# A change to a kernel

A Trainium2 kernel in raw Bass. Each change is traced through the code before it is run; then its result is given, and at the end why.

## The inputs

From the reference program:

~~~python
kernel_name = 'mk_conv_seq_d1_conv_nhwc256_r2_4ada1e'
~~~

The reference program's inputs, by name, type and shape:

~~~text
x: float32 [16, 32, 32, 128]
L0_conv_ln_gamma: float32 [128]
L0_conv_ln_beta: float32 [128]
L0_conv_mlp_w1: float32 [32, 4]
L0_conv_mlp_b1: float32 [32]
L0_conv_mlp_w2: float32 [4, 32]
L0_conv_mlp_b2: float32 [4]
L0_conv_in_w: float32 [256, 128]
L0_conv_in_b: float32 [256]
L0_conv_gru_wih_f: float32 [384, 256]
L0_conv_gru_whh_f: float32 [384, 128]
L0_conv_gru_bih_f: float32 [384]
L0_conv_gru_bhh_f: float32 [384]
L0_conv_gru_wih_b: float32 [384, 256]
L0_conv_gru_whh_b: float32 [384, 128]
L0_conv_gru_bih_b: float32 [384]
L0_conv_gru_bhh_b: float32 [384]
L0_conv_out_w: float32 [128, 256]
L0_conv_out_b: float32 [128]
~~~

## The kernel

This version passes the check below. Parts that the changes do not touch are left out, as marked.

~~~python
from contextlib import ExitStack
import concourse.bass as bass
from concourse import mybir
P = 128
B, H, WD, C = 16, 32, 32, 128
L = H * WD
DI = 2 * C
HID = 128
TB = 8
NBLK = L // TB
RING = 2 * TB
COLS = 2 * B
TPP = L // P
EDGE = 2 * TB
EARLY = 16
SLOTS = 4
JA = 2
J_PE = 3
N_PE = 13
BIG = 1.5 * 2.0 ** 12
NORM_MIN = 2.0 ** 5
TOP = 2.0 ** 14
EPS = 1e-5
F32 = mybir.dt.float32
BF16 = mybir.dt.bfloat16
F16 = mybir.dt.float16
I32 = mybir.dt.int32
ALU = mybir.AluOpType
ACT = mybir.ActivationFunctionType
AX = mybir.AxisListType.X
G_R, G_Z, G_N, G_HN = range(4)
C_IDENT = 0
C_LEFT = C_IDENT + P
C_LEFT_EDGE = C_LEFT + P
C_RIGHT = C_LEFT_EDGE + P
C_RIGHT_EDGE = C_RIGHT + P
C_DIFF = C_RIGHT_EDGE + P
C_RESIZE = C_DIFF + P
C_WEIGHTS = C_RESIZE + P
C_POOL = C_WEIGHTS + 3 * TPP
C_IND = C_POOL + 3 * TPP * 4
C_END = C_IND + 2 * P
def shape_constants():
    import numpy as np
    t = np.zeros((P, C_END), np.float32)
    t[:, C_IDENT:C_IDENT + P] = np.eye(P)
    resize = np.zeros((H, H))
    taps = np.zeros((WD, 3))
    edge = np.full(H, 3.0)
    edge[[0, H - 1]] = 2.0
    for i in range(H):
        src = min(max((i + 0.5) * (H + 2) / H - 0.5, 0.0), H + 1)
        lo = int(np.floor(src))
        w = src - lo
        for k, v in ((lo, 1.0 - w), (min(lo + 1, H + 1), w)):
            row = k - 1
            taps[i, row - i + 1] += v
            row = -row if row < 0 else (2 * (H - 1) - row if row > H - 1 else row)
            resize[row, i] += v
    pool_h = resize @ edge
    share = 1.0 / (9.0 * H * WD)
    per_row = P // H
    weights = t[:, C_WEIGHTS:C_WEIGHTS + 3 * TPP].reshape(P, 3, TPP)
    pool = np.zeros((P, 3, TPP, 4))
    for p in range(P):
        h, k = divmod(p, per_row)
        if k > 0:
            t[p - 1, C_LEFT + p] = 1.0
        else:
            t[p, C_LEFT_EDGE + p] = 1.0
        if k < per_row - 1:
            t[p + 1, C_RIGHT + p] = 1.0
        else:
            t[p, C_RIGHT_EDGE + p] = 1.0
        if 0 < h < H - 1:
            t[p + per_row, C_DIFF + p] = 1.0 / C
            t[p - per_row, C_DIFF + p] = -1.0 / C
        for h2 in range(H):
            t[p, C_RESIZE + h2 * per_row + k] = resize[h, h2] / C
        for j in range(TPP):
            w = k * TPP + j
            weights[p, :, j] = taps[w]
            pool[p, 0, j, 0] = pool_h[h] * edge[w] * share / C
            pool[p, 1, j, 1] = edge[h] * pool_h[w] * share
            pool[p, 0:2, j, 2] = 0.5 * pool[p, 0:2, j, 0:2].sum(-1)
            pool[p, 2, j, 3] = edge[h] * edge[w] * share
    t[:, C_WEIGHTS:C_WEIGHTS + 3 * TPP] = weights.reshape(P, 3 * TPP)
    t[:, C_POOL:C_POOL + 3 * TPP * 4] = pool.reshape(P, 3 * TPP * 4)
    ind = t[:, C_IND:C_IND + 2 * P].reshape(P, TB, 2, B)
    for part in range(3):
        for d in range(2):
            ind[3 * d + part, :, d, :] = 1.0
    t[:, C_IND:C_IND + 2 * P] = ind.reshape(P, 2 * P)
    return t
def build(nc, x, gamma, beta, w1t, b1, w2t, b2, in_w, in_b, wiht, whht, bih, bhh, outwt, out_b, consts, out):
    ctx = ExitStack()
    def sb(name, shape, dt=F32):
        return ctx.enter_context(nc.sbuf_tensor(name, shape, dt))
    def sem(name):
        return ctx.enter_context(nc.semaphore(name))
# ... lines 101 to 112 left out
    gray = sb("gray", [P, B, TPP + 2])
    beta_sum = sb("beta_sum", [P, 1])
    ones = sb("ones", [P, P])
    gb = sb("gb", [P, 2])
    eps = sb("eps", [P, 1])
    table = sb("table", [P, 1])
    con = sb("con", [P, C_END])
    ind = sb("ind", [6, 2 * P], BF16)
    inw = sb("inw", [P, DI // P, C])
# ... lines 122 to 129 left out
    sk = sb("sk", [P, 2])
    usual = sb("usual", [1, 1], I32)
    wcomb = sb("wcomb", [P, 2, 3 * HID])
    outw = sb("outw", [P, 2, C])
    bfold = sb("bfold", [P, 2, 3])
    bih_col = sb("bih_col", [P, 2, 3])
    bhh_col = sb("bhh_col", [P, 2, 3])
    bias_col = sb("bias_col", [P, 9])
    bias_bf = sb("bias_bf", [P, 3, 9], BF16)
    bias_part = sb("bias_part", [P, 9 * 3])
    bias6 = sb("bias6", [6, 4 * HID], BF16)
    obias = sb("obias", [3, C], BF16)
    ones3 = sb("ones3", [3, P], BF16)
    mlp1 = sb("mlp1", [4, 32])
    mlpb1 = sb("mlpb1", [32, 1])
    mlp2 = sb("mlp2", [32, 4])
    mlpb2 = sb("mlpb2", [P, 4])
    room = xin[:, 0].rearrange("p j c -> p (j c)")
    vert = room[:, 0:B * (TPP + 2)].rearrange("p (b j) -> p b j", b=B)
    wide = xin[:, 1].rearrange("p j c -> p (j c)").rearrange("p (k b j) -> p k b j", k=8, b=B)
    horiz, across = wide[:, 0], wide[:, 1]
    taps = wide[:, 2:5]
    turned_gap = wide[:, 5]
    scores = sb("scores", [4, B])
    hid1 = sb("hid1", [32, B])
    terms = sb("terms", [32, 4, B])
    lg = sb("lg", [P, 4, B])
    peak = sb("peak", [P, B])
    total_p = sb("total_p", [P, B])
    below = sb("below", [P, 3, B])
    mask = sb("mask", [P, B], I32)
    state = sb("state", [P, 2, RING + 1, 3 * B])
    drive = sb("drive", [P, 2, 3 * COLS])
    halves = sb("halves", [P, 2, 2, 2, B], F16)
    rpair = sb("rpair", [P, 2, 2 * COLS])
    gain = sb("gain", [P, 2, 3 * COLS])
    pair = [ctx.enter_context(nc.psum_tensor(f"bank{i}", [P, 1024], F32)) for i in range(4)]
    bank = [pair[i // 2][:, 512 * (i % 2):512 * (i % 2 + 1)] for i in range(8)]
    R, Z = bank[0:2], bank[2:4]
    NX = (bank[4:6], bank[6:8])
    Y = [R[q][:, 2 * P:4 * P] for q in range(2)]
    def candidate_of(q, e, d):
        return NX[q][d][:, 2 * P + 2 * B * e:2 * P + 2 * B * (e + 1)]
# ... lines 173 to 175 left out
    stats_set = sem("stats_set")
    moments_set = sem("moments_set")
    std_set = sem("std_set")
    rstd_set = sem("rstd_set")
    shift_set = sem("shift_set")
    xhat_act = sem("xhat_act")
    xhat_pool = sem("xhat_pool")
    gray_sum = sem("gray_sum")
    select_rest = sem("select_rest")
    fold_set = sem("fold_set")
    link_g = sem("link_g")
    xT_set = sem("xT_set")
    seq_set = sem("seq_set")
    w_mm = sem("w_mm")
    link_v = sem("link_v")
    bias_split = sem("bias_split")
    bias_mm = sem("bias_mm")
    bias_rows = sem("bias_rows")
    cast_set = sem("cast_set")
# ... lines 195 to 198 left out
    gray_set = sem("gray_set")
    halo_mm = sem("halo_mm")
    halo_set = sem("halo_set")
    diff_mm = sem("diff_mm")
    horiz_set = sem("horiz_set")
    vert_set = sem("vert_set")
    resize_mm = sem("resize_mm")
    gap_set = sem("gap_set")
    terms_set = sem("terms_set")
    high_set = sem("high_set")
    weights_set = sem("weights_set")
    scores_mm = sem("scores_mm")
    scores_set = sem("scores_set")
    hid_mm = sem("hid_mm")
    hid_set = sem("hid_set")
    logits_mm = sem("logits_mm")
    logits_set = sem("logits_set")
    exp_set = sem("exp_set")
    select_done = sem("select_done")
    init_done = sem("init_done")
    reset_pre = [sem(f"reset_pre{d}") for d in range(2)]
    update_pre = [sem(f"update_pre{d}") for d in range(2)]
    reset_and_hn = [sem(f"reset_and_hn{d}") for d in range(2)]
    update_ready = [sem(f"update_ready{d}") for d in range(2)]
    cand_pre = [sem(f"cand_pre{d}") for d in range(2)]
    state_ready = [sem(f"state_ready{d}") for d in range(2)]
    halves_ready = [sem(f"halves_ready{d}") for d in range(2)]
    drive_ready = [sem(f"drive_ready{d}") for d in range(2)]
    square_set = sem("square_set")
# ... lines 228 to 239 left out
    N_PARAM = 16
    N_FIRST = 4
    def place(s, d):
        return s if d == 0 else TB - 1 - s
    def state_of(r, d):
        return state[:, d, r // TB * TB + place(r % TB, d), :].rearrange("p (n k) -> p n k", k=3)
    def thirds_of(t, e, d):
        return t[:, e, 3 * B * d:3 * B * (d + 1)].rearrange("p (n k) -> p n k", k=3)
    def tile_of(k):
        early = k if k < EARLY else k - (NBLK - 2 * EARLY)
        return xin[:, early // TPP, early % TPP, :] if min(k, NBLK - 1 - k) < EARLY else tiles[:, k, :]
    block = ctx.enter_context(nc.Block())
    @block.sync
    def _(sp):
        def load_image(n):
            if n >= SLOTS:
                sp.wait_ge(gray_sum, n + (1 - SLOTS))
                sp.wait_ge(xT_set, n + (1 - SLOTS))
            sp.dma_start(xin[:, n % SLOTS].rearrange("p j c -> p (j c)"), x_part[n]).then_inc(x_in[n % SLOTS], 16)
        load_image(0)
        load_image(1)
        for dst, src in ((con[:, 0:P], consts[:, 0:P]), (gb[:, 0:1], gamma), (gb[:, 1:2], beta),
                         (gamma_row[:, :], gamma.rearrange("c a -> a c").to_broadcast((P, C)))):
            sp.dma_start(dst, src).then_inc(first_in, 16)
        load_image(2)
        load_image(3)
        params = (
            (inw[:, :, :], in_w.rearrange("(k p) c -> p k c", p=P)),
            (inb[:, :], in_b),
            (wih[:, 0], wiht[0].rearrange("(k p) m -> p k m", p=P)),
            (wih[:, 1], wiht[1].rearrange("(k p) m -> p k m", p=P)),
            (whh[:, 0], whht[0]), (whh[:, 1], whht[1]),
            (outw[:, 0], outwt[0:HID]), (outw[:, 1], outwt[HID:2 * HID]),
            (mlp1[:, :], w1t), (mlpb1[:, :], b1), (mlp2[:, :], w2t),
            (mlpb2[:, :], b2.to_broadcast((P, 4))),
            (bih_col[:, :, :], bih), (bhh_col[:, :, :], bhh), (bias_col[:, 8:9], out_b),
            (con[:, P:C_END], consts[:, P:C_END]),
        )
        assert len(params) == N_PARAM
        for n in range(SLOTS, B):
            load_image(n)
            if n < 2 * SLOTS:
                for dst, src in params[(n - SLOTS) * 4:(n - SLOTS + 1) * 4]:
                    sp.dma_start(dst, src).then_inc(w_in, 16)
        sp.wait_ge(select_done, 1)
        def tile_rows(t, k):
            return t[:, k * TB:(k + 1) * TB, :].rearrange("b s c -> s b c")
        def load_tiles(k, q, wait):
            if wait is not None:
                sp.wait_ge(y_used, wait)
            for kk in (k, k * -1 + (NBLK - 1)):
                sp.dma_start(tile_of(kk), tile_rows(x_tok, kk)).then_inc(tile_in[q], 16)
        load_tiles(0, 0, None)
        load_tiles(1, 1, None)
        for i in range(1, NBLK // 4):
            for q in range(2):
# ... lines 296 to 306 left out
    N_INIT = 12
    @block.gpsimd
    def _(g):
        g.memset(ones[:, :], 1.0).then_inc(init_done, 1)
        g.memset(rpair[:, :, :], 0.0).then_inc(init_done, 1)
        for e in range(2):
# ... lines 313 to 320 left out
        def normalise(n):
            q = n % SLOTS
            g.wait_ge(shift_set, n + 1)
            for j in range(JA, TPP):
                ins = g.tensor_scalar(xin[:, q, j, :], xin[:, q, j, :], rstd[:, q, j:j + 1], shift[:, q, j:j + 1],
                                      ALU.mult, ALU.add)
            ins.then_inc(xhat_pool, 1)
# ... lines 328 to 330 left out
        links = [0]
        def link(ins):
            links[0] += 1
            ins.then_inc(link_g, 1)
            g.wait_ge(link_g, links[0])
# ... lines 336 to 347 left out
        g.tensor_copy(bias_part[:, :].rearrange("p (n k) -> p k n", k=3), bias_bf[:, :, :]).then_inc(bias_split, 1)
        g.tensor_copy(ind[:, :], con[0:6, C_IND:C_IND + 2 * P]).then_inc(cast_set, 1)
    @block.scalar
    def _(act):
        def deviation(n):
            q = n % SLOTS
            act.wait_ge(moments_set, n + 1)
            act.activation(std[:, q, :], moments[:, q, :, 1], ACT.Sqrt, bias=eps[:, 0:1]).then_inc(std_set, 1)
        def normalise(n):
            q = n % SLOTS
            act.wait_ge(shift_set, n + 1)
            for j in range(JA):
                ins = act.activation(xin[:, q, j, :], xin[:, q, j, :], ACT.Identity,
                                     bias=shift[:, q, j:j + 1], scale=rstd[:, q, j:j + 1])
            ins.then_inc(xhat_act, 1)
        def evacuate_rows(n):
            act.wait_ge(xT_set, n + 1)
            act.activation(seq[:, n, :].rearrange("c (p j) -> c p j", j=TPP),
                           pair[n % 2][:, :].rearrange("c (j p) -> c p j", j=TPP),
                           ACT.Identity, bias=gb[:, 1:2], scale=gb[:, 0:1]).then_inc(seq_set, 1)
        def evacuate_columns(n):
            act.activation(seq_v[:, n, :].rearrange("c (m j h) -> c j m h", m=WD // TPP, j=TPP),
                           pair[n % 2][:, :].rearrange("c (j h m) -> c j m h", j=TPP, m=WD // TPP),
                           ACT.Identity, bias=gb[:, 1:2], scale=gb[:, 0:1]).then_inc(seq_set, 1)
        act.wait_ge(eps_set, 1)
        act.activation(table[:, :], eps[:, :], ACT.Sqrt)
        deviation(0)
        act.wait_ge(first_in, 16 * N_FIRST)
        for n in range(B):
# ... lines 377 to 387 left out
            if n == 13:
                act.wait_ge(norm_mm, 1)
                act.activation(norm[:, 0:1], bank[5][:, 4 * B:4 * B + 1], ACT.Sqrt).then_inc(norm_set, 1)
            if n == 14:
                act.wait_ge(w_mm, 1)
                for d in range(2):
                    ins = act.copy(bfold[:, d, :], bank[6 + d][:, 3 * HID:3 * HID + 3])
                ins.then_inc(fold_set, 1)
        evacuate_rows(B - 1)
        evacuate_columns(B - 1)
        act.wait_ge(scale_set, 1)
        w_all = whh[:, :, :].rearrange("p d n -> p (d n)")
        parts = [wsplit[:, k].rearrange("p d n -> p (d n)") for k in range(3)]
        act.activation(parts[0], w_all, ACT.Identity, scale=sk[:, 0:1]).then_inc(high_set, 1)
        act.activation(parts[2], w_all, ACT.Identity, scale=sk[:, 1:2]).then_inc(weights_set, 1)
        for d in range(2):
            act.activation(wcomb[:, d, :], bank[6 + d][:, 0:3 * HID], ACT.Identity,
                           scale=sk[:, 0:1]).then_inc(fold_set, 1)
        act.wait_ge(bias_mm, 1)
        act.copy(bias6[:, :], bank[0][0:6, :])
        act.copy(obias[:, :], bank[1][0:3, 0:C]).then_inc(bias_rows, 1)
        act.wait_ge(logits_set, 1)
        act.activation(lg[:, :, :], lg[:, :, :], ACT.Exp).then_inc(exp_set, 1)
        act.activation(table[:, :], eps[:, :], ACT.Sigmoid)
        act.wait_ge(init_done, N_INIT)
        def body(base, inverse, negative):
            for r in range(RING):
                q, s, e = r // TB, r % TB, r % 2
                turn = base + (r + 1)
                for d in range(2):
                    at = place(s, d) * COLS + d * B
                    act.wait_ge(reset_pre[d], turn)
                    act.activation(rpair[:, e, 2 * B * d:2 * B * (d + 1)].rearrange("p (n k) -> p n k", k=2)[:, :, 1],
                                   R[q][:, at:at + B], ACT.Sigmoid, scale=inverse).then_inc(reset_and_hn[d], 1)
                    act.wait_ge(update_pre[d], turn)
                    act.activation(thirds_of(gain, e, d)[:, :, 1],
                                   Z[q][:, at:at + B], ACT.Sigmoid, scale=negative).then_inc(update_ready[d], 1)
                    act.wait_ge(cand_pre[d], turn)
                    act.activation(thirds_of(drive, e, d)[:, :, 0],
                                   candidate_of(q, e, d).rearrange("p (n k) -> p n k", k=2)[:, :, 1],
                                   ACT.Tanh, scale=negative).then_inc(drive_ready[d], 1)
        def recurrence(inverse, negative):
            for i in range(L // RING):
                body(i * RING, inverse, negative)
# ... lines 432 to 437 left out
    def _(pe):
        identity = con[:, C_IDENT:C_IDENT + P]
        def one(out, w, m, start=True):
            return nc.tensor.matmul(out, w, m, start=start, stop=True, skip_group_check=True)
        def transposes(n):
            pe.wait_ge(xhat_pool, n + 1)
            pe.wait_ge(xhat_act, n + 1)
            if n >= 2:
                pe.wait_ge(seq_set, 2 * n - 2)
            for j in range(TPP):
                ins = nc.tensor.transpose(pair[n % 2][:, j * P:(j + 1) * P], xin[:, n % SLOTS, j, :], identity)
            ins.then_inc(xT_set, 1)
        def gray_columns(n):
            pe.wait_ge(seq_set, 2 * n + 1)
            tokens = seq[:, n, :].rearrange("c (p j) -> c p j", j=TPP)
            for j in range(TPP - J_PE, TPP):
                at = n * J_PE + j - (TPP - J_PE)
                ins = one(bank[4][:, at:at + 1], tokens[:, :, j], ones[:, 0:1])
            ins.then_inc(gray_mm, 1)
        def products(d, k):
            return nc.tensor.matmul(bank[6 + d][:, 0:3 * HID], inw[:, k, :], wih[:, d, k, :],
                                    start=(k == 0), stop=(k == DI // P - 1), skip_group_check=True)
        def folded(d, g):
            for k in range(DI // P):
                ins = nc.tensor.matmul(bank[6 + d][:, 3 * HID + g:3 * HID + g + 1],
                                       wih[:, d, k, g * HID:(g + 1) * HID], inb[:, k:k + 1],
                                       start=False, stop=(k == DI // P - 1), skip_group_check=True)
            return ins
        pe.wait_ge(first_in, 16 * N_FIRST)
        for n in range(B):
            transposes(n)
            if n == 1:
                pe.wait_ge(init_done, N_INIT)
                one(bank[5][:, 4 * B + 1:4 * B + 2], ones[:, :], gb[:, 1:2]).then_inc(beta_mm, 1)
            if 2 <= n < N_PE + 2:
                gray_columns(n - 2)
# ... lines 474 to 477 left out
            if n == 12:
                pe.wait_ge(square_set, 1)
                one(bank[5][:, 4 * B:4 * B + 1], ones[:, :], sums[:, :]).then_inc(norm_mm, 1)
                for g in range(3):
                    folded(0, g)
            if n == 13:
                for g in range(3):
                    ins = folded(1, g)
                ins.then_inc(w_mm, 1)
        def matrix(at):
            return con[:, at:at + P]
        halo = bank[5][:, 0:2 * B].rearrange("p (e b) -> p e b", e=2)
        across_v = bank[5][:, P:P + B * (TPP + 2)]
        across_h = bank[4][:, 2 * P:3 * P]
        pe.wait_ge(gray_sum, B)
        pe.wait_ge(gray_set, 1)
        one(halo[:, 0, :], matrix(C_LEFT), gray[:, :, TPP])
        one(halo[:, 0, :], matrix(C_LEFT_EDGE), gray[:, :, 2], start=False)
        one(halo[:, 1, :], matrix(C_RIGHT), gray[:, :, 1])
        one(halo[:, 1, :], matrix(C_RIGHT_EDGE), gray[:, :, TPP - 1], start=False).then_inc(halo_mm, 1)
        pe.wait_ge(halo_set, 1)
        one(across_v, matrix(C_DIFF), gray[:, :, :].rearrange("p b j -> p (b j)")).then_inc(diff_mm, 1)
        pe.wait_ge(horiz_set, 1)
        one(across_h, matrix(C_RESIZE), horiz.rearrange("p b j -> p (b j)")).then_inc(resize_mm, 1)
        def pooled(which, values, first=False):
            for j in range(TPP):
                at = C_POOL + (which * TPP + j) * 4
                ins = one(bank[2][0:4, 0:B], con[:, at:at + 4], values[:, :, j], start=first and j == 0)
            return ins
        pe.wait_ge(seq_set, 2 * B)
        pooled(0, horiz, first=True)
        pe.wait_ge(vert_set, 1)
        pooled(1, vert[:, :, 1:TPP + 1])
        pe.wait_ge(bias_split, 1)
        for g in range(4):
            nc.tensor.transpose(bank[0][0:6, g * HID:(g + 1) * HID], bias_part[:, 6 * g:6 * g + 6], identity)
        nc.tensor.transpose(bank[1][0:3, 0:C], bias_part[:, 24:27], identity).then_inc(bias_mm, 1)
        pe.wait_ge(gap_set, 1)
        pooled(2, turned_gap).then_inc(scores_mm, 1)
        pe.wait_ge(scores_set, 1)
        one(bank[3][0:32, 0:B], mlp1[:, :], scores[:, :]).then_inc(hid_mm, 1)
        pe.wait_ge(terms_set, 1)
        one(bank[3][:, P:P + 4 * B], ones[0:32, :], terms[:, :, :].rearrange("k c b -> k (c b)")).then_inc(logits_mm, 1)
        pe.wait_ge(fold_set, 3)
        def mm(o, w, m, start=False):
            return nc.tensor.matmul(o, w, m, start=start, stop=True, skip_group_check=True)
        def nx(q, d):
            return NX[q][d][:, 0:2 * P].rearrange("p (s b k) -> p s b k", s=TB, k=2)
        def gate(banks, q):
            return banks[q][:, 0:TB * COLS].rearrange("p (s d b) -> p s d b", s=TB, d=2)
        def fill_bias(q, which):
            bk = (R if which == G_R else Z)[q]
            return mm(bk[:, 0:2 * TB * B], bias6[:, which * HID:(which + 1) * HID], ind[:, :], start=True)
        def fill_bias_half(q, which, d):
            k = 0 if which == G_HN else 1
            return mm(nx(q, d)[:, :, :, k], bias6[:, which * HID:(which + 1) * HID],
                      ind[:, :].rearrange("p (s d b) -> p s d b", s=TB, d=2)[:, :, d, :],
                      start=(which == G_HN))
        def fill_input(q, kblk, g, d):
            kk = kblk if d == 0 else NBLK - 1 - kblk
            src = seq[:, :, kk * TB:(kk + 1) * TB].rearrange("c b s -> c s b")
            w = wcomb[:, d, g * HID:(g + 1) * HID]
            if g == G_N:
                return mm(nx(q, d)[:, :, :, 1], w, src)
            return mm(gate(R if g == G_R else Z, q)[:, :, d, :], w, src)
        FILL_BIAS = [(fill_bias, G_R), (fill_bias_half, G_HN, 0), (fill_bias, G_Z), (fill_bias_half, G_HN, 1),
                     None, (fill_bias_half, G_N, 0), (fill_bias_half, G_N, 1), None]
        FILL_INPUT = [None, None, (G_R, 0), (G_R, 1), (G_Z, 0), (G_Z, 1), (G_N, 0), (G_N, 1)]
        def project(q, d, start=False):
            h = state[:, d, q * TB:(q + 1) * TB, :].rearrange("p s (b k) -> p (s b) k", k=3)[:, :, 1]
            return mm(Y[q][:, d * C:(d + 1) * C], h, outw[:, d, :], start=start)
        def output_bias(q):
            return mm(Y[q][:, 0:C], ones3[:, :], obias[:, :])
        def step(base, r, d):
            q, s, e = r // TB, r % TB, r % 2
            low, high = halves[:, 1 - e, d, 0, :], halves[:, 1 - e, d, 1, :]
            at = place(s, d)
            out_of = {G_R: gate(R, q)[:, at, d, :], G_Z: gate(Z, q)[:, at, d, :], G_N: nx(q, d)[:, at, :, 0]}
            def run(g, parts):
                for k, h in parts:
                    ins = mm(out_of[g], wsplit[:, k, d, g * HID:(g + 1) * HID], h)
                return ins
            if base + r > 0:
                pe.wait_ge(halves_ready[d], base + r)
            o, others = 1 - d, base + (r + d)
            alone = isinstance(base, int) and base + r + d == 0
            if not alone:
                pe.wait_ge(reset_and_hn[o], 2 * others)
            parts = ((0, high), (1, high), (2, low))
            run(G_R, parts).then_inc(reset_pre[d], 1)
            run(G_N, parts).then_inc(reset_and_hn[d], 1)
            if not alone:
                pe.wait_ge(update_ready[o], others)
            run(G_Z, parts).then_inc(update_pre[d], 1)
        def body(base, kblk, last=False):
            for r in range(RING):
                q, s = r // TB, r % TB
                filling = not (last and q == 1)
                done = kblk + q - 1
                step(base, r, 0)
                if filling and FILL_BIAS[s] is not None:
                    fill, *what = FILL_BIAS[s]
                    fill(1 - q, *what)
                if s == 4 and done >= 0:
                    output_bias(1 - q).then_inc(y_ready, 1)
                step(base, r, 1)
                if s == 0 and done >= 0:
                    if done > 0:
                        pe.wait_ge(y_used, 2 * done)
                    project(1 - q, 0, start=not filling)
                if s == 1 and done >= 0:
                    project(1 - q, 1)
                if filling and FILL_INPUT[s] is not None:
                    fill_input(1 - q, kblk + (q + 1), *FILL_INPUT[s])
        pe.wait_ge(bias_rows, 1)
        pe.wait_ge(cast_set, 2)
        pe.wait_ge(weights_set, 2)
        pe.wait_ge(init_done, N_INIT)
        for g in (G_R, G_Z):
            fill_bias(0, g)
        for g in (G_HN, G_N):
            for d in range(2):
                fill_bias_half(0, g, d)
        pe.wait_ge(select_done, 1)
        for g in (G_R, G_N, G_Z):
            fill_input(0, 0, g, 0)
        for g in (G_R, G_N, G_Z):
            fill_input(0, 0, g, 1)
        for i in range(L // RING - 1):
            body(i * RING, i * 2)
        body(L - RING, NBLK - 2, last=True)
        for d in range(2):
            pe.wait_ge(state_ready[d], L)
        pe.wait_ge(y_used, 2 * (NBLK - 1))
        project(1, 0, start=True)
        project(1, 1)
        output_bias(1).then_inc(y_ready, 1)
    @block.vector
    def _(dve):
        v = nc.vector
        links = [0]
        def link(ins):
            links[0] += 1
            ins.then_inc(link_v, 1)
            dve.wait_ge(link_v, links[0])
        v.memset(ones3[:, :], 1.0).then_inc(cast_set, 1)
        v.memset(eps[:, :], EPS).then_inc(eps_set, 1)
        def statistics(n):
            q = n % SLOTS
            dve.wait_ge(x_in[q], 16 * (n // SLOTS) + 16)
            for j in range(TPP):
                ins = v.bn_stats(out=stats[:, q, j, :], in_=xin[:, q, j, :])
            ins.then_inc(stats_set, 1)
            dve.wait_ge(stats_set, n + 1)
            for j in range(TPP):
                ins = v.bn_aggr(out=moments[:, q, j, :], in_=stats[:, q, j, :])
            ins.then_inc(moments_set, 1)
        def scales(n):
            q = n % SLOTS
            dve.wait_ge(std_set, n + 1)
            v.reciprocal(rstd[:, q, :], std[:, q, :]).then_inc(rstd_set, 1)
            dve.wait_ge(rstd_set, n + 1)
            dve.wait_ge(moments_set, n + 1)
            v.scalar_tensor_tensor(out=shift[:, q, :], in0=moments[:, q, :, 0], scalar=-1.0, in1=rstd[:, q, :],
                                   op0=ALU.mult, op1=ALU.mult).then_inc(shift_set, 1)
        def gray_sums(n):
            dve.wait_ge(xhat_act, n + 1)
            dve.wait_ge(xhat_pool, n + 1)
            if n > 0:
                dve.wait_ge(gray_sum, n)
            for j in range(TPP - J_PE if n < N_PE else TPP):
                ins = v.scalar_tensor_tensor(out=weighted[:, j, :], in0=xin[:, n % SLOTS, j, :], scalar=1.0, in1=gamma_row[:, :],
                                             op0=ALU.mult, op1=ALU.mult, accum_out=gray[:, n, 1 + j:2 + j])
            ins.then_inc(gray_sum, 1)
        statistics(0)
        scales(0)
        dve.wait_ge(first_in, 16 * N_FIRST)
        for n in range(B):
# ... lines 656 to 661 left out
            if n == 4:
                dve.wait_ge(beta_mm, 1)
                v.tensor_copy(beta_sum[:, :], bank[5][:, 4 * B + 1:4 * B + 2]).then_inc(beta_set, 1)
        dve.wait_ge(gray_mm, N_PE)
        dve.wait_ge(beta_set, 1)
        v.tensor_scalar(gray[:, 0:N_PE, TPP - J_PE + 1:TPP + 1],
                        bank[4][:, 0:N_PE * J_PE].rearrange("p (b j) -> p b j", j=J_PE),
                        beta_sum[:, 0:1], None, ALU.subtract).then_inc(gray_set, 1)
        gray_sums(B - 1)
        def absolute(dst, src):
            return v.scalar_tensor_tensor(out=dst, in0=src, scalar=-1.0, in1=src, op0=ALU.mult, op1=ALU.max)
        dve.wait_ge(norm_set, 1)
        link(v.tensor_scalar(norm[:, 0:1], norm[:, 0:1], NORM_MIN, None, ALU.max))
        link(v.tensor_scalar(norm[:, 1:2].bitcast(I32), norm[:, 0:1].bitcast(I32), 0x7F800000, None, ALU.bitwise_and))
        v.tensor_scalar(scale[:, 0:1], norm[:, 1:2], 1.0 / TOP, None, ALU.mult)
        link(v.tensor_scalar(scale[:, 1:2], norm[:, 1:2], -1.0 / TOP, None, ALU.mult))
        v.reciprocal(sk[:, :], scale[:, :])
        v.tensor_scalar(usual[:, :], norm[0:1, 1:2], NORM_MIN, None, ALU.is_le).then_inc(scale_set, 1)
        dve.wait_ge(halo_mm, 1)
        v.tensor_copy(gray[:, :, 0::TPP + 1].rearrange("p b e -> p e b"),
                      bank[5][:, 0:2 * B].rearrange("p (e b) -> p e b", e=2)).then_inc(halo_set, 1)
        dve.wait_ge(halo_set, 1)
        link(v.tensor_tensor(across, gray[:, :, 2:TPP + 2], gray[:, :, 0:TPP], ALU.subtract))
        absolute(horiz, across).then_inc(horiz_set, 1)
        dve.wait_ge(diff_mm, 1)
        link(v.tensor_copy(vert[:, :, :], bank[5][:, P:P + B * (TPP + 2)].rearrange("p (b j) -> p b j", b=B)))
        absolute(vert, vert).then_inc(vert_set, 1)
        dve.wait_ge(vert_set, 1)
        for k in range(3):
            tap = con[:, C_WEIGHTS + k * TPP:C_WEIGHTS + (k + 1) * TPP].unsqueeze(1).to_broadcast([P, B, TPP])
            ins = v.tensor_tensor(taps[:, k], vert[:, :, k:k + TPP], tap, ALU.mult)
        link(ins)
        link(v.tensor_tensor(taps[:, 0], taps[:, 0], taps[:, 1], ALU.add))
        link(v.tensor_tensor(taps[:, 0], taps[:, 0], taps[:, 2], ALU.add))
        dve.wait_ge(resize_mm, 1)
        link(v.tensor_tensor(across, bank[4][:, 2 * P:3 * P].rearrange("p (b j) -> p b j", b=B), taps[:, 0], ALU.subtract))
        absolute(turned_gap, across).then_inc(gap_set, 1)
        dve.wait_ge(high_set, 1)
        v.scalar_tensor_tensor(out=wsplit[:, 1].rearrange("p d n -> p (d n)"), in0=whh[:, :, :].rearrange("p d n -> p (d n)"),
                               scalar=sk[:, 0:1], in1=wsplit[:, 0].rearrange("p d n -> p (d n)"),
                               op0=ALU.mult, op1=ALU.subtract).then_inc(weights_set, 1)
        dve.wait_ge(scores_mm, 1)
        v.tensor_copy(scores[:, :], bank[2][0:4, 0:B]).then_inc(scores_set, 1)
        dve.wait_ge(hid_mm, 1)
        link(v.tensor_scalar(hid1[:, :], bank[3][0:32, 0:B], mlpb1[:, 0:1], 0.0, ALU.add, ALU.max))
        v.tensor_tensor(terms[:, :, :], hid1[:, :].unsqueeze(1).to_broadcast([32, 4, B]),
                        mlp2[:, :].unsqueeze(2).to_broadcast([32, 4, B]), ALU.mult).then_inc(terms_set, 1)
        dve.wait_ge(logits_mm, 1)
        link(v.tensor_tensor(lg[:, :, :], bank[3][:, P:P + 4 * B].rearrange("p (c b) -> p c b", c=4),
                             mlpb2[:, :].unsqueeze(2).to_broadcast([P, 4, B]), ALU.add))
        link(v.tensor_reduce(peak[:, :], lg[:, :, :].rearrange("p c b -> p b c"), AX, ALU.max))
        v.tensor_tensor(lg[:, :, :], lg[:, :, :], peak[:, :].unsqueeze(1).to_broadcast([P, 4, B]), ALU.subtract).then_inc(logits_set, 1)
        dve.wait_ge(exp_set, 1)
        link(v.tensor_reduce(total_p[:, :], lg[:, :, :].rearrange("p c b -> p b c"), AX, ALU.add))
        link(v.reciprocal(total_p[:, :], total_p[:, :]))
        link(v.tensor_tensor(lg[:, :, :], lg[:, :, :], total_p[:, :].unsqueeze(1).to_broadcast([P, 4, B]), ALU.mult))
        v.tensor_tensor(below[:, 0, :], lg[:, 0, :], lg[:, 1, :], ALU.is_lt)
        link(v.tensor_tensor(below[:, 1, :], lg[:, 2, :], lg[:, 3, :], ALU.max))
        link(v.tensor_tensor(below[:, 2, :], below[:, 1, :], lg[:, 1, :], ALU.is_le))
        link(v.tensor_tensor(mask[:, :], below[:, 0, :], below[:, 2, :], ALU.mult))
        dve.wait_ge(seq_set, 2 * B)
        def select(t0, t1):
            return v.copy_predicated(seq[:, :, t0:t1], mask[:, :].unsqueeze(2).to_broadcast([P, B, t1 - t0]),
                                     seq_v[:, :, t0:t1])
        select(0, EDGE)
        select(L - EDGE, L).then_inc(select_done, 1)
        dve.wait_ge(init_done, N_INIT)
        def add_output(j, d):
            dve.wait_ge(y_ready, j + 1)
            dve.wait_ge(tile_in[j % 2], min(32 * (j // 2 + 1), 8 * NBLK))
            kk = j if d == 0 else NBLK - 1 - j
            t = tile_of(kk)
            v.tensor_tensor(t, Y[j % 2][:, d * C:(d + 1) * C], t, ALU.add).then_inc(y_used, 1)
        def candidate(base, r, d):
            q, s, e = r // TB, r % TB, r % 2
            turn = base + (r + 1)
            at = place(s, d) * 2 * B
            dve.wait_ge(reset_and_hn[d], 2 * turn)
            v.tensor_tensor_scan(candidate_of(q, e, d),
                                 rpair[:, e, 2 * B * d:2 * B * (d + 1)], NX[q][d][:, at:at + 2 * B], 0.0,
                                 ALU.mult, ALU.add).then_inc(cand_pre[d], 1)
        def new_state(base, r, d):
            e, cols = r % 2, slice(3 * B * d, 3 * B * (d + 1))
            ring = r // TB * TB + place(r % TB, d)
            turn = base + (r + 1)
            dve.wait_ge(drive_ready[d], 2 * turn - 1)
            if turn == 1:
                dve.wait_ge(update_ready[d], turn)
            v.tensor_tensor_scan(state[:, d, ring, :], gain[:, e, cols], drive[:, e, cols], 0.0,
                                 ALU.mult, ALU.subtract).then_inc(state_ready[d], 1)
        def split_state(base, r, d):
            e = r % 2
            new = state_of(r, d)
            dve.wait_ge(state_ready[d], base + (r + 1))
            slot = r // TB * TB + place(r % TB, d)
            both = state[:, d, slot::RING - slot, 1::3]
            v.scalar_tensor_tensor(out=halves[:, e, d, :, :], in0=new[:, :, 2].unsqueeze(1).to_broadcast([P, 2, B]),
                                   scalar=-BIG, in1=both, op0=ALU.add, op1=ALU.subtract).then_inc(halves_ready[d], 1)
        def hold_state(base, r, d):
            e = r % 2
            old = state_of((r - 1) % RING, d)
            dve.wait_ge(update_ready[d], base + (r + 1))
            v.scalar_tensor_tensor(out=thirds_of(drive, e, d)[:, :, 1], in0=thirds_of(gain, e, d)[:, :, 1], scalar=-1.0,
                                   in1=old[:, :, 1], op0=ALU.add, op1=ALU.mult).then_inc(drive_ready[d], 1)
        SELECT_AT = (0, 1, 2, 3, 4, 6)
        SHARE = (0, 10, 20, 31)
        def select_piece(kblk, n):
            side, third = n % 2, n // 2
            t0, t1 = (EDGE + kblk * SHARE[-1] + SHARE[third + k] for k in range(2))
            return select(t0, t1) if side == 0 else select(L - t1, L - t0)
        def body(base, kblk):
            for r in range(RING):
                q, s = r // TB, r % TB
                candidate(base, r, 0)
                if base + r > 0:
                    hold_state(base, r, 0)
                if s in (5, 7) and kblk + q > 0:
                    add_output(kblk + q - 1, (s - 5) // 2)
                if kblk + q < EARLY and s in SELECT_AT:
                    ins = select_piece(kblk + q, SELECT_AT.index(s))
                    if kblk + q == EARLY - 1 and s == SELECT_AT[-1]:
                        ins.then_inc(select_rest, 1)
                new_state(base, r, 0)
                candidate(base, r, 1)
                split_state(base, r, 0)
                if base + r > 0:
                    hold_state(base, r, 1)
                new_state(base, r, 1)
                split_state(base, r, 1)
# ... lines 791 to 795 left out
def kernel(x, L0_conv_ln_gamma, L0_conv_ln_beta, L0_conv_mlp_w1, L0_conv_mlp_b1, L0_conv_mlp_w2, L0_conv_mlp_b2,
# ... lines 797 to 801 left out
    def both(f, b):
        return np.stack([np.asarray(f), np.asarray(b)])
    def turned(a):
        return np.ascontiguousarray(np.swapaxes(np.asarray(a), -1, -2))
    def column(a):
        return np.asarray(a)[:, None]
# ... lines 808 to 819 left out
    for name, a in arrays.items():
        a = np.ascontiguousarray(a)
        fed[f"in_{name}"] = a
        aps.append(nc.dram_tensor(f"in_{name}", a.shape, mybir.dt.from_np(a.dtype), kind="ExternalInput").ap())
    aps.append(nc.dram_tensor("out", (B, H, WD, C), F32, kind="ExternalOutput").ap())
# ... lines 825 to 828 left out
~~~

## The check

Each version is built for the chip and then run in the instruction-level simulator with its race detector on. The run must end, and the outputs must be finite and agree with the reference within bounds. A version can fail by a data race, a semaphore race, a deadlock, NaN or inf, wrong values, a read of memory that it has not written, or a refusal by the build. The simulator fills memory that was never written with NaN and refuses most reads of bytes that still belong to an earlier tile. The race detector takes semaphore waits and drains, with what follows from them, as order. Queue order serves between TensorE's matmuls and transposes, except in the row-tile case below; on another engine it does not order a compute instruction's write after an earlier compute instruction's read, whatever the distance. It also counts as data races, when nothing orders them, two engines on one PSUM bank and 32-partition quadrant, reads included; two matmuls from different row tiles of one tiling mode into one bank and quadrant; and two Pool instructions in which different Q7 cores both read or both write the same 16 partitions, the cores being counted from each operand's start partition. A wait on an engine's compute instruction covers its earlier compute instructions. Most reads of SBUF or PSUM bytes last written under another tensor's name are refused, padding included.

## Change 1, to the kernel above

~~~diff
--- before.py
+++ after.py
@@ -31,13 +31,12 @@
 G_R, G_Z, G_N, G_HN = range(4)
 C_IDENT = 0
 C_LEFT = C_IDENT + P
-C_LEFT_EDGE = C_LEFT + P
-C_RIGHT = C_LEFT_EDGE + P
-C_RIGHT_EDGE = C_RIGHT + P
-C_DIFF = C_RIGHT_EDGE + P
+C_RIGHT = C_LEFT + P
+C_DIFF = C_RIGHT + P
 C_RESIZE = C_DIFF + P
 C_WEIGHTS = C_RESIZE + P
-C_POOL = C_WEIGHTS + 3 * TPP
+C_EDGE = C_WEIGHTS + 3 * TPP
+C_POOL = C_EDGE + 2
 C_IND = C_POOL + 3 * TPP * 4
 C_END = C_IND + 2 * P
 def shape_constants():
@@ -67,11 +66,11 @@
         if k > 0:
             t[p - 1, C_LEFT + p] = 1.0
         else:
-            t[p, C_LEFT_EDGE + p] = 1.0
+            t[p, C_EDGE] = 1.0
         if k < per_row - 1:
             t[p + 1, C_RIGHT + p] = 1.0
         else:
-            t[p, C_RIGHT_EDGE + p] = 1.0
+            t[p, C_EDGE + 1] = 1.0
         if 0 < h < H - 1:
             t[p + per_row, C_DIFF + p] = 1.0 / C
             t[p - per_row, C_DIFF + p] = -1.0 / C
@@ -142,8 +141,7 @@
     ones3 = sb("ones3", [3, P], BF16)
     mlp1 = sb("mlp1", [4, 32])
     mlpb1 = sb("mlpb1", [32, 1])
-    mlp2 = sb("mlp2", [32, 4])
-    mlpb2 = sb("mlpb2", [P, 4])
+    mlp2 = sb("mlp2", [33, 4])
     room = xin[:, 0].rearrange("p j c -> p (j c)")
     vert = room[:, 0:B * (TPP + 2)].rearrange("p (b j) -> p b j", b=B)
     wide = xin[:, 1].rearrange("p j c -> p (j c)").rearrange("p (k b j) -> p k b j", k=8, b=B)
@@ -151,8 +149,8 @@
     taps = wide[:, 2:5]
     turned_gap = wide[:, 5]
     scores = sb("scores", [4, B])
-    hid1 = sb("hid1", [32, B])
-    terms = sb("terms", [32, 4, B])
+    hid1 = sb("hid1", [33, B])
+    terms = sb("terms", [33, 4, B])
     lg = sb("lg", [P, 4, B])
     peak = sb("peak", [P, B])
     total_p = sb("total_p", [P, B])
@@ -182,6 +180,7 @@
     xhat_pool = sem("xhat_pool")
     gray_sum = sem("gray_sum")
     select_rest = sem("select_rest")
+    select_edge = sem("select_edge")
     fold_set = sem("fold_set")
     link_g = sem("link_g")
     xT_set = sem("xT_set")
@@ -205,6 +204,7 @@
     resize_mm = sem("resize_mm")
     gap_set = sem("gap_set")
     terms_set = sem("terms_set")
+    taps_set = sem("taps_set")
     high_set = sem("high_set")
     weights_set = sem("weights_set")
     scores_mm = sem("scores_mm")
@@ -270,8 +270,8 @@
             (wih[:, 1], wiht[1].rearrange("(k p) m -> p k m", p=P)),
             (whh[:, 0], whht[0]), (whh[:, 1], whht[1]),
             (outw[:, 0], outwt[0:HID]), (outw[:, 1], outwt[HID:2 * HID]),
-            (mlp1[:, :], w1t), (mlpb1[:, :], b1), (mlp2[:, :], w2t),
-            (mlpb2[:, :], b2.to_broadcast((P, 4))),
+            (mlp1[:, :], w1t), (mlpb1[:, :], b1), (mlp2[0:32, :], w2t),
+            (mlp2[32:33, :], b2),
             (bih_col[:, :, :], bih), (bhh_col[:, :, :], bhh), (bias_col[:, 8:9], out_b),
             (con[:, P:C_END], consts[:, P:C_END]),
         )
@@ -395,6 +395,7 @@
                 ins.then_inc(fold_set, 1)
         evacuate_rows(B - 1)
         evacuate_columns(B - 1)
+        act.activation(table[:, :], eps[:, :], ACT.Exp)
         act.wait_ge(scale_set, 1)
         w_all = whh[:, :, :].rearrange("p d n -> p (d n)")
         parts = [wsplit[:, k].rearrange("p d n -> p (d n)") for k in range(3)]
@@ -491,11 +492,9 @@
         across_h = bank[4][:, 2 * P:3 * P]
         pe.wait_ge(gray_sum, B)
         pe.wait_ge(gray_set, 1)
-        one(halo[:, 0, :], matrix(C_LEFT), gray[:, :, TPP])
-        one(halo[:, 0, :], matrix(C_LEFT_EDGE), gray[:, :, 2], start=False)
-        one(halo[:, 1, :], matrix(C_RIGHT), gray[:, :, 1])
-        one(halo[:, 1, :], matrix(C_RIGHT_EDGE), gray[:, :, TPP - 1], start=False).then_inc(halo_mm, 1)
-        pe.wait_ge(halo_set, 1)
+        one(halo[:, 0, :], matrix(C_LEFT), gray[:, :, TPP]).then_inc(halo_mm, 1)
+        one(halo[:, 1, :], matrix(C_RIGHT), gray[:, :, 1]).then_inc(halo_mm, 1)
+        pe.wait_ge(halo_set, 2)
         one(across_v, matrix(C_DIFF), gray[:, :, :].rearrange("p b j -> p (b j)")).then_inc(diff_mm, 1)
         pe.wait_ge(horiz_set, 1)
         one(across_h, matrix(C_RESIZE), horiz.rearrange("p b j -> p (b j)")).then_inc(resize_mm, 1)
@@ -517,7 +516,7 @@
         pe.wait_ge(scores_set, 1)
         one(bank[3][0:32, 0:B], mlp1[:, :], scores[:, :]).then_inc(hid_mm, 1)
         pe.wait_ge(terms_set, 1)
-        one(bank[3][:, P:P + 4 * B], ones[0:32, :], terms[:, :, :].rearrange("k c b -> k (c b)")).then_inc(logits_mm, 1)
+        one(bank[3][:, P:P + 4 * B], ones[0:33, :], terms[:, :, :].rearrange("k c b -> k (c b)")).then_inc(logits_mm, 1)
         pe.wait_ge(fold_set, 3)
         def mm(o, w, m, start=False):
             return nc.tensor.matmul(o, w, m, start=start, stop=True, skip_group_check=True)
@@ -557,17 +556,15 @@
                 for k, h in parts:
                     ins = mm(out_of[g], wsplit[:, k, d, g * HID:(g + 1) * HID], h)
                 return ins
-            if base + r > 0:
-                pe.wait_ge(halves_ready[d], base + r)
+            if base + r == 0:
+                return
+            pe.wait_ge(halves_ready[d], base + r)
             o, others = 1 - d, base + (r + d)
-            alone = isinstance(base, int) and base + r + d == 0
-            if not alone:
-                pe.wait_ge(reset_and_hn[o], 2 * others)
+            pe.wait_ge(reset_and_hn[o], 2 * others)
             parts = ((0, high), (1, high), (2, low))
             run(G_R, parts).then_inc(reset_pre[d], 1)
             run(G_N, parts).then_inc(reset_and_hn[d], 1)
-            if not alone:
-                pe.wait_ge(update_ready[o], others)
+            pe.wait_ge(update_ready[o], others)
             run(G_Z, parts).then_inc(update_pre[d], 1)
         def body(base, kblk, last=False):
             for r in range(RING):
@@ -598,11 +595,16 @@
         for g in (G_HN, G_N):
             for d in range(2):
                 fill_bias_half(0, g, d)
+        for d in range(2):
+            pe.wait_ge(select_edge, d + 1)
+            if d == 1:
+                pe.wait_ge(reset_and_hn[0], 2)
+            fill_input(0, 0, G_R, d).then_inc(reset_pre[d], 1)
+            fill_input(0, 0, G_N, d).then_inc(reset_and_hn[d], 1)
+            if d == 1:
+                pe.wait_ge(update_ready[0], 1)
+            fill_input(0, 0, G_Z, d).then_inc(update_pre[d], 1)
         pe.wait_ge(select_done, 1)
-        for g in (G_R, G_N, G_Z):
-            fill_input(0, 0, g, 0)
-        for g in (G_R, G_N, G_Z):
-            fill_input(0, 0, g, 1)
         for i in range(L // RING - 1):
             body(i * RING, i * 2)
         body(L - RING, NBLK - 2, last=True)
@@ -622,6 +624,7 @@
             dve.wait_ge(link_v, links[0])
         v.memset(ones3[:, :], 1.0).then_inc(cast_set, 1)
         v.memset(eps[:, :], EPS).then_inc(eps_set, 1)
+        link(v.memset(hid1[32:33, :], 1.0))
         def statistics(n):
             q = n % SLOTS
             dve.wait_ge(x_in[q], 16 * (n // SLOTS) + 16)
@@ -677,24 +680,28 @@
         link(v.tensor_scalar(scale[:, 1:2], norm[:, 1:2], -1.0 / TOP, None, ALU.mult))
         v.reciprocal(sk[:, :], scale[:, :])
         v.tensor_scalar(usual[:, :], norm[0:1, 1:2], NORM_MIN, None, ALU.is_le).then_inc(scale_set, 1)
-        dve.wait_ge(halo_mm, 1)
-        v.tensor_copy(gray[:, :, 0::TPP + 1].rearrange("p b e -> p e b"),
-                      bank[5][:, 0:2 * B].rearrange("p (e b) -> p e b", e=2)).then_inc(halo_set, 1)
-        dve.wait_ge(halo_set, 1)
+        for e in range(2):
+            dve.wait_ge(halo_mm, e + 1)
+            v.scalar_tensor_tensor(out=gray[:, :, e * (TPP + 1)], in0=gray[:, :, 2 + e * (TPP - 3)],
+                                   scalar=con[:, C_EDGE + e:C_EDGE + e + 1], in1=bank[5][:, e * B:(e + 1) * B],
+                                   op0=ALU.mult, op1=ALU.add).then_inc(halo_set, 1)
+        dve.wait_ge(halo_set, 2)
         link(v.tensor_tensor(across, gray[:, :, 2:TPP + 2], gray[:, :, 0:TPP], ALU.subtract))
         absolute(horiz, across).then_inc(horiz_set, 1)
         dve.wait_ge(diff_mm, 1)
-        link(v.tensor_copy(vert[:, :, :], bank[5][:, P:P + B * (TPP + 2)].rearrange("p (b j) -> p b j", b=B)))
-        absolute(vert, vert).then_inc(vert_set, 1)
+        diff = bank[5][:, P:P + B * (TPP + 2)].rearrange("p (b j) -> p b j", b=B)
+        v.tensor_scalar(vert.bitcast(I32), diff.bitcast(I32), 0x7FFFFFFF, None, ALU.bitwise_and).then_inc(vert_set, 1)
         dve.wait_ge(vert_set, 1)
         for k in range(3):
             tap = con[:, C_WEIGHTS + k * TPP:C_WEIGHTS + (k + 1) * TPP].unsqueeze(1).to_broadcast([P, B, TPP])
-            ins = v.tensor_tensor(taps[:, k], vert[:, :, k:k + TPP], tap, ALU.mult)
-        link(ins)
-        link(v.tensor_tensor(taps[:, 0], taps[:, 0], taps[:, 1], ALU.add))
-        link(v.tensor_tensor(taps[:, 0], taps[:, 0], taps[:, 2], ALU.add))
+            v.tensor_tensor(taps[:, k], vert[:, :, k:k + TPP], tap, ALU.mult).then_inc(taps_set, 1)
+        dve.wait_ge(taps_set, 2)
+        v.tensor_tensor(taps[:, 0], taps[:, 0], taps[:, 1], ALU.add).then_inc(taps_set, 1)
+        dve.wait_ge(taps_set, 4)
         dve.wait_ge(resize_mm, 1)
-        link(v.tensor_tensor(across, bank[4][:, 2 * P:3 * P].rearrange("p (b j) -> p b j", b=B), taps[:, 0], ALU.subtract))
+        v.tensor_tensor(taps[:, 2], bank[4][:, 2 * P:3 * P].rearrange("p (b j) -> p b j", b=B), taps[:, 2], ALU.subtract).then_inc(taps_set, 1)
+        dve.wait_ge(taps_set, 5)
+        link(v.tensor_tensor(across, taps[:, 2], taps[:, 0], ALU.subtract))
         absolute(turned_gap, across).then_inc(gap_set, 1)
         dve.wait_ge(high_set, 1)
         v.scalar_tensor_tensor(out=wsplit[:, 1].rearrange("p d n -> p (d n)"), in0=whh[:, :, :].rearrange("p d n -> p (d n)"),
@@ -703,28 +710,29 @@
         dve.wait_ge(scores_mm, 1)
         v.tensor_copy(scores[:, :], bank[2][0:4, 0:B]).then_inc(scores_set, 1)
         dve.wait_ge(hid_mm, 1)
-        link(v.tensor_scalar(hid1[:, :], bank[3][0:32, 0:B], mlpb1[:, 0:1], 0.0, ALU.add, ALU.max))
-        v.tensor_tensor(terms[:, :, :], hid1[:, :].unsqueeze(1).to_broadcast([32, 4, B]),
-                        mlp2[:, :].unsqueeze(2).to_broadcast([32, 4, B]), ALU.mult).then_inc(terms_set, 1)
+        link(v.tensor_scalar(hid1[0:32, :], bank[3][0:32, 0:B], mlpb1[:, 0:1], 0.0, ALU.add, ALU.max))
+        v.tensor_tensor(terms[:, :, :], hid1[:, :].unsqueeze(1).to_broadcast([33, 4, B]),
+                        mlp2[:, :].unsqueeze(2).to_broadcast([33, 4, B]), ALU.mult).then_inc(terms_set, 1)
         dve.wait_ge(logits_mm, 1)
-        link(v.tensor_tensor(lg[:, :, :], bank[3][:, P:P + 4 * B].rearrange("p (c b) -> p c b", c=4),
-                             mlpb2[:, :].unsqueeze(2).to_broadcast([P, 4, B]), ALU.add))
-        link(v.tensor_reduce(peak[:, :], lg[:, :, :].rearrange("p c b -> p b c"), AX, ALU.max))
-        v.tensor_tensor(lg[:, :, :], lg[:, :, :], peak[:, :].unsqueeze(1).to_broadcast([P, 4, B]), ALU.subtract).then_inc(logits_set, 1)
+        logits = bank[3][:, P:P + 4 * B].rearrange("p (c b) -> p c b", c=4)
+        link(v.tensor_reduce(peak[:, :], logits.rearrange("p c b -> p b c"), AX, ALU.max))
+        v.tensor_tensor(lg[:, :, :], logits, peak[:, :].unsqueeze(1).to_broadcast([P, 4, B]), ALU.subtract).then_inc(logits_set, 1)
         dve.wait_ge(exp_set, 1)
         link(v.tensor_reduce(total_p[:, :], lg[:, :, :].rearrange("p c b -> p b c"), AX, ALU.add))
         link(v.reciprocal(total_p[:, :], total_p[:, :]))
         link(v.tensor_tensor(lg[:, :, :], lg[:, :, :], total_p[:, :].unsqueeze(1).to_broadcast([P, 4, B]), ALU.mult))
-        v.tensor_tensor(below[:, 0, :], lg[:, 0, :], lg[:, 1, :], ALU.is_lt)
-        link(v.tensor_tensor(below[:, 1, :], lg[:, 2, :], lg[:, 3, :], ALU.max))
+        v.tensor_tensor(below[:, 1, :], lg[:, 2, :], lg[:, 3, :], ALU.max)
+        link(v.tensor_tensor(below[:, 0, :], lg[:, 0, :], lg[:, 1, :], ALU.is_lt))
         link(v.tensor_tensor(below[:, 2, :], below[:, 1, :], lg[:, 1, :], ALU.is_le))
         link(v.tensor_tensor(mask[:, :], below[:, 0, :], below[:, 2, :], ALU.mult))
         dve.wait_ge(seq_set, 2 * B)
         def select(t0, t1):
             return v.copy_predicated(seq[:, :, t0:t1], mask[:, :].unsqueeze(2).to_broadcast([P, B, t1 - t0]),
                                      seq_v[:, :, t0:t1])
-        select(0, EDGE)
-        select(L - EDGE, L).then_inc(select_done, 1)
+        select(0, TB).then_inc(select_edge, 1)
+        select(L - TB, L).then_inc(select_edge, 1)
+        select(TB, EDGE)
+        select(L - EDGE, L - TB).then_inc(select_done, 1)
         dve.wait_ge(init_done, N_INIT)
         def add_output(j, d):
             dve.wait_ge(y_ready, j + 1)
~~~

### Trace

1. The diff, hunk by hunk.
- Constants: `C_LEFT_EDGE` and `C_RIGHT_EDGE` go; two columns `C_EDGE` sit between the weights and the pool.
- `shape_constants`: the edge ones move to `t[p, C_EDGE]` and `t[p, C_EDGE + 1]`.
- Buffers: `mlp2`, `hid1`, `terms` grow to 33 partitions; `mlpb2` goes.
- Semaphores: `select_edge`, `taps_set`.
- Sync: `b2` loads into `mlp2[32:33, :]`.
- Scalar: an extra `ACT.Exp` into `table`.
- Tensor, halo: four matmuls become two, each adding 1 to `halo_mm`; `halo_set` is awaited at 2.
- Tensor, logits: contraction of 33 rows.
- Tensor, `step`: returns for turn 0; the first block's input fills now raise the gate semaphores.
- Vector: memset of `hid1[32:33]`, halo fix-up in a loop, bitwise `vert`, reordered `taps`, logits read in place from PSUM, four selects.

2. Do the constants overlap? TPP = 8, so the weights take 24 columns, `C_EDGE` the next 2, and the pool 96 from `C_EDGE + 2`. The write-backs cover exactly 24 and 96 columns, so the two edge columns survive. With per_row = 4, k = 0 sets the left mask and k = 3 the right one. The load `con[:, P:C_END]` includes them. Agrees.

3. Are the edge formulas the same? Previously the left edge added `gray[:, :, 2]` and the right one `gray[:, :, TPP - 1]` = column 7. The new index `2 + e * (TPP - 3)` gives 2 and 7, and the outputs `e * (TPP + 1)` give columns 0 and 9. The values are right: mask times neighbour plus PSUM.

4. Are the new halo accesses ordered? Tensor queue:
`one(halo[:, 0, :], matrix(C_LEFT), gray[:, :, TPP]).then_inc(halo_mm, 1)`
`one(halo[:, 1, :], matrix(C_RIGHT), gray[:, :, 1]).then_inc(halo_mm, 1)`
`pe.wait_ge(halo_set, 2)`
Vector, e = 0: `dve.wait_ge(halo_mm, e + 1)`, thus 1, then a read of `bank[5][:, 0:B]`.
`halo` is `bank[5][:, 0:2 * B]`: columns 0 to 15 for e = 0 and 16 to 31 for e = 1. `bank[5]` is `pair[2][:, 512:1024]`, 512 fp32 words, one 2 KiB bank. Both matmuls write 128 partitions, hence all four quadrants.

After the first matmul completes, `halo_mm` is 1 and the vector read may start. The second matmul has no wait before it, so it may be writing bank 5 at that moment. The columns are disjoint, but the Trainium skill's page on PSUM says that two engines on one bank and quadrant collide even at disjoint columns, with an error and wrong data.

5. Does something else order that pair? For the second matmul to come before the read, vector would need `halo_mm` at 2 or a later tensor semaphore; it has waited for 1 only. For the read to come before the matmul, tensor would need a wait on `halo_set` between the two matmuls; the only one, for 2, comes after both. The earlier `gray_sum` and `gray_set` waits concern vector work before the halo read. Vector's norm chain probably delays its read past both matmuls in time, but that is timing, not a wait. The pair remains unordered: a bank conflict. The old code incremented `halo_mm` once, on the last of its four matmuls, so it had no such pair.

6. The e = 1 trip waits for `halo_mm` at 2 and is clean; `across_v`, in the same bank, waits for `halo_set` at 2, so it follows both reads. `gray` columns 0 and 9 are written while tensor reads columns 8 and 1: different bytes.

7. `vert`: the sign is cleared through I32 views of the same 4-byte elements, from PSUM to SBUF, one PSUM input. The source matmul is covered by `diff_mm`. It closes.

8. `taps_set`: three products give 1, 2, 3; the first add waits for 2 and brings 4. The wait for 4 covers the third product too. The subtraction brings 5, and `across` follows the wait for 5. All increments come from one engine in order. The earlier reader of `across` precedes `horiz_set`, which tensor awaited before `resize_mm`. It closes.

9. The 33rd row: `hid1[32:33]` is memset early and linked; rows 0 to 31 are written and linked before `terms`. `mlp2[32]` receives `b2`, whose old broadcast implies a [1, 4] source. The sum over 33 rows of ones gives logits plus bias. `ones[0:33]` is inside an initialised buffer, and both operands start at partition 0. Parameter count: still 16. The printed lines agree.

10. Logits from bank 3: the reduce and the subtraction follow `logits_mm`. The next tensor writes before `select_edge` go to banks 0, 2, 4 and 5; bank 3 is Z[1], filled only in `body`, after `select_done`. No conflict. `below` reordered: the link on row 0 covers the earlier row 1.

11. First turn: for d = 0, tensor waits for `select_edge` 1, which covers tokens 0 to 7; for d = 1, it waits for 2, covering the last 8. R of d = 1 shares bank 0 with scalar's sigmoid, and the wait for `reset_and_hn[0]` at 2 (tensor 1, scalar 1) holds it. Z of d = 1 waits for `update_ready[0]` at 1. Candidates lie in banks 4 and 5, apart per direction. A zero state needs no recurrent matmuls. At r = 1 the counts are as before: `reset_and_hn[1]` reaches 2 after turn 0, `halves_ready[0]` 1. In a middle turn, base + r = 500, the waits are unchanged. No deadlock appears: select work does not depend on these fills, and `body` awaits `select_done`.

12. `ACT.Exp` into `table` adds only a warm-up write to a buffer nobody reads in printed lines.

13. Weighing: arithmetic, counts and the first turn hold. The one fault is on bank 5: vector's e = 0 halo read, released at `halo_mm` 1, against tensor's second halo matmul, with no wait either way. The detector judges by order rather than by timing, so it is expected to report this pair as a data race.

Verdict before the run: it fails with a data race (chance of passing: 4 in 100).

### Result

The version failed with a data race.

~~~text
PsumBankConflict: PSUM bank conflict (core 0): DVE READ(bank2) and the earlier PE WRITE(bank2) both use PSUM bank 5, partitions 0-31, and nothing orders them: the earlier instruction is PE instruction #187 and engine DVE is only synchronized with PE instructions through #186.
Prior Instruction I-25706 :  PE Matmult out=[dt.float32@bank2_set+528:[[1024, 128], [1, 16]]] in=[dt.float32@gray_set+1:[[160, 128], [10, 16]], dt.float32@con_set+256:[[1018, 128], [1, 128]]] start_tensor_calc=True stop_tensor_calc=True tile_size=(128, 128) tile_position=(0, 0)  update:S[halo_mm]++1
Current Instruction I-52886 : DVE TensorScalarPtr wait:S[halo_mm]>=1 out=[dt.float32@gray_set:[[160, 128], [10, 16]]] in=[dt.float32@gray_set+2:[[160, 128], [10, 16]], dt.float32@con_set+664:[[1018, 128], [1, 1]], dt.float32@bank2_set+512:[[1024, 128], [1, 16]]] op0=AluOpType.mult reverse0=False op1=AluOpType.add reverse1=False apply_transpose=False is_tensor_scalar_addr=False is_scalar_tensor_tensor=True is_tensor_tensor_scan=False negate_second_output=False  update:S[halo_set]++1
~~~

## Trying a fix

Steps 4 and 5 found this pair: PE instruction #187 is the C_RIGHT matmul (con_set+256) into bank2_set+528, and DVE's halo read at bank2_set+512 waits only for halo_mm>=1, which reaches #186. Both use PSUM bank 5, so the two need an order; the patch makes the first read follow both matmuls.

~~~diff
--- before.py
+++ after.py
@@ -681,6 +681,6 @@
         v.reciprocal(sk[:, :], scale[:, :])
         v.tensor_scalar(usual[:, :], norm[0:1, 1:2], NORM_MIN, None, ALU.is_le).then_inc(scale_set, 1)
+        dve.wait_ge(halo_mm, 2)
         for e in range(2):
-            dve.wait_ge(halo_mm, e + 1)
             v.scalar_tensor_tensor(out=gray[:, :, e * (TPP + 1)], in0=gray[:, :, 2 + e * (TPP - 3)],
                                    scalar=con[:, C_EDGE + e:C_EDGE + e + 1], in1=bank[5][:, e * B:(e + 1) * B],
~~~

A wait for 2 puts both halo reads after both matmuls, and the next tensor write to bank 5 still waits for halo_set at 2. The two increments of halo_mm come before any wait of tensor on halo_set, so no deadlock arises. The masks and separate edge results stay. The remaining risk is a fault hidden behind this stop, in the bitwise vert, the 33-row contraction or the first turn's counts; each recounts cleanly. Chance of passing: 88 in 100.

The patched version passed the check.

The run confirms that a wait for `halo_mm` at 2 before both halo reads ends the conflict, in the simulator and not on a chip. The patch cures the fault. It gives up the overlap of the first edge fix-up with the second matmul, so the first matmul's increment alone no longer releases anything. The other hunks passed together, and none was tested alone.

## Why change 1 failed

The deciding rule is in the message and on the Trainium skill's page on PSUM: two engines may not use one bank and quadrant at once, whatever the columns. Before the change, `halo_mm` rose only on the last of the halo matmuls, so its first value already covered every write that the copy could meet.

The PSUM page says that a real overlap raises a collision error and mostly corrupts the read, so on a chip the result would be at risk whenever the two overlap; how often they would was not measured.

The trace in hindsight. Steps 4 and 5 decided it, and they hold.

The patched version keeps the other hunks and passed, which agrees with steps 7 to 11 in the simulator, though no run tested any of those hunks alone.

To carry over. When one completion signal for several matmuls into a PSUM bank is split into one per matmul, check that no read or write of another engine that an earlier signal releases can run beside a later matmul into the same bank and quadrant, even at disjoint columns.
